# Two-layer graph convolution with added nearest-neighbour edges, residual and layer norm

A Trainium2 kernel in raw Bass, and a series of changes to it. Each change is traced through the code, then its result is given.

SP streams the 16 by 16 blocks of the adjacency matrix through a ring of SBUF slots, while VectorE adds them into row sums and scales `xs` by the inverse roots. PE accumulates stage-1 products for block `b` in PSUM bank `b % YB`, and the products listed in `two` are formed later in banks 2 and 3 from rounded and remainder halves. The first layer's result `y` then passes through `W1`, a leaky ReLU and squared norms, and eight groups of eight tiles are scored to find each row's four nearest neighbours. A tail applies the second layer with the neighbour terms, `W2`, the residual and the layer norm. Regions such as `R1` and `R2` are reused between stages, and counted semaphores order the engines.

## The inputs

The reference program's inputs, by name, type and shape:

~~~text
x: float32 [8192, 128]
adj: float32 [8192, 8192]
L0_gnn_W1: float32 [128, 128]
L0_gnn_b1: float32 [128]
L0_gnn_W2: float32 [128, 128]
L0_gnn_b2: float32 [128]
~~~

## The kernel

This version passes the check below. Parts that the changes do not touch are left out, as marked.

~~~python
import itertools
import numpy as np
import concourse.bass as bass
from concourse import mybir
from contextlib import ExitStack
F32 = mybir.dt.float32
F32R = mybir.dt.float32r
U32 = mybir.dt.uint32
ALU = mybir.AluOpType
ACT = mybir.ActivationFunctionType
AX = mybir.AxisListType.X
N, D, P = 8192, 128, 128
T = N // P
BC = 512
B = N // BC
TB = BC // P
KNN, TOP = 4, 8
GT = 8
G = T // GT
HB = 9
EC = 2 * BC
NE = N // EC
SQH = B // 2
SLOTS_A, SLOTS_B = 14, 4
SLOTS_2, SLOTS_X = 6, 2
SLOTS_Y = {16: 2 * B // 4, 17: 3 * B // 4}
STREAM_END = 12
ORDER_2 = (0, B - 1, B - 2) + tuple(range(1, B - 2))
YB = 7
DEFER = (0, 1, 2, 3, 4, 4, 3, 2, 2, 1, 0, 0, 0, 0, 0, 0)
AHEAD = 3
RAW_T = 6
BY_POOL = 2
LIGHTS, HEAVIES = range(HB), range(HB, B)
LAST = (G - 1) * GT // TB
FIN = (0, 1, 2, 9, 3, 10, 4, 11, 5, 12, 6, 7, 13, 8, 14, 15)
FIN_AT = (27, 33, 39, 46, 52, 58, 65, 71, 77, 84, 90, 96, 103, 109, 116, 129)
SLOT = TB * BC
PT = 2
PIECE = PT * BC
PIECES = GT // PT
RAW, SPLIT = 3, 2
LN_EPS, D2_EPS, SLOPE = 1e-5, 1e-10, 0.1
C_ID, C_WIN = 0, P
WIN = P + 2 * (SQH - 1)
C_E = C_WIN + WIN
C_MASK = C_E + SQH * P
C_ALL = C_MASK + 2
def constants():
# ... lines 50 to 56 left out
    return c
def held(b):
    return range(b - DEFER[b], b)
def plan_ab():
    loads, products, closed = [], [], {}
    for b in range(B):
        keep = [q for q in range(b + 1, B) if b in held(q)]
        low = list(range(b))
        high = [q for q in range(b + 1, B) if q not in keep]
        order = []
        while low or high:
            more_high = len(high) * (len(order) + 1) > 0 and len(high) >= len(low)
            order.append((high if more_high else low).pop(0))
        order += keep[::-1] + [b]
        loads.append(order)
    for b in range(B):
        on_arrival = [q for q in loads[b] if q < b]
        ahead = sum(q < b - 1 for q in loads[b][:AHEAD + 1])
        late = [] if b == 0 else [(b - 1, b - 1)] + [(r, b - 1) for r in reversed(held(b - 1))]
        products.append([(b, q) for q in on_arrival[:ahead]] + late + [(b, q) for q in on_arrival[ahead:]])
    products.append([(B - 1, B - 1)] + [(r, B - 1) for r in held(B - 1)])
    two = [(b, q) for b in ORDER_2 for q in range(b + 1, B) if b not in held(q)]
    return loads, products, two
def plan_tail():
    quads = [(HB, h) for h in range(LAST)]
    quads += [(b, h) for b in LIGHTS for h in range(LAST, B)]
    quads += [(HB, h) for h in range(LAST, B)]
    quads += [(b, h) for b in HEAVIES[1:] for h in range(B)]
    return quads
def build(nc, x, at, W1, b1, W2, b2, consts, out, xs_dram, xh_dram, xl_dram, acc_dram):
    loads, products, two = plan_ab()
    one = [(b, q) for b in range(B) for q in loads[b]]
    n_one = len(one)
    tail = plan_tail()
    load_at = {bq: n for n, bq in enumerate(one)}
    flat = [bq for part_ in products for bq in part_]
    prod_at = {bq: n + 1 for n, bq in enumerate(flat)}
    closed = {b: max(prod_at[bq] for bq in flat if bq[0] == b) for b in range(B)}
    def left(n):
        b, q = one[n]
        if (b, q) not in prod_at:
            return n + 2
        return n + 3 if q < b else B * (q + 1) + AHEAD + 4
    n_slots = SLOTS_A + SLOTS_X + len(SLOTS_Y)
    slot_of, turn_of, before_of, now = [], [], [], [None] * n_slots
    uses = [0] * n_slots
    def next_slot(n, may):
        def free_at(k):
            if now[k] is None:
                return n_one + SLOTS_B + 1 if SLOTS_A <= k < SLOTS_A + SLOTS_X else -1
            return left(now[k]) if now[k] < n_one else now[k] + 3
        return min((free_at(k), k) for k in may)[1]
    for n in range(n_one + len(two)):
        if n < n_one - STREAM_END:
            k = next_slot(n, [*range(SLOTS_A), *(k for k, b in SLOTS_Y.items() if left(n) <= B * (b + 1))])
        elif n < n_one:
            k = next_slot(n, range(SLOTS_2))
        else:
            k = next_slot(n, [*range(SLOTS_B), *range(SLOTS_A, SLOTS_A + SLOTS_X)])
        slot_of.append(k)
        before_of.append(now[k])
        uses[k] += 1
        turn_of.append(16 * uses[k])
        now[k] = n
    last_in = {}
# ... lines 122 to 124 left out
    with ctx:
        top_of = {"next": -(-nc.sbuf_base // 64) * 64}
        def sb(name, shape, dt=F32, at=None):
            if at is None:
                at = top_of["next"]
                top_of["next"] += -(-int(np.prod(shape[1:])) * 4 // 64) * 64
            top_of[name] = at
            return nc.alloc_sbuf_tensor_at(name, shape, dt, offset=at)
        def sem(name):
            return ctx.enter_context(nc.semaphore(name))
# ... lines 135 to 182 left out
        def cut(n):
            at_[0] += n
            return R2[:, at_[0] - n:at_[0]]
# ... lines 186 to 201 left out
        def half_of_xs(part, q):
            if q >= B - 2:
                return x_last[:, q - (B - 2), part]
            return (xsh, xsl)[part][:, q * TB:(q + 1) * TB]
# ... lines 206 to 210 left out
        def low_tile(t):
            return xsl[:, t] if t < (G - 2) * GT else xsh[:, t + GT]
# ... lines 213 to 216 left out
        def cut1(n):
            bt[0] += n
            return R1[:, bt[0] - n:bt[0]]
# ... lines 220 to 226 left out
        def cut2(n):
            ct[0] += n
            return small[:, ct[0] - n:ct[0]]
# ... lines 230 to 232 left out
        PS = ctx.enter_context(nc.psum_tensor("PS", [P, 8, BC], F32))
# ... lines 234 to 250 left out
        al_ok = sem("al_ok")
        y_ok = sem("y_ok")
        zraw = sem("zraw")
        zn_ok = sem("zn_ok")
# ... lines 255 to 281 left out
        s_acc_in = sem("s_acc_in")
        ld_b = [sem(f"ld_b{s}") for s in range(RAW)]
        prodb = sem("prodb")
        flushed = sem("flushed")
        s_split = sem("s_split")
        s_xs = [sem(f"s_xs{k}") for k in range(2)]
        ld_t = [sem(f"ld_t{k}") for k in range(RAW_T)]
        rounded = sem("rounded")
        rest = sem("rest")
        idx_ok = sem("idx_ok")
        xgh_ok = sem("xgh_ok")
        d2_ok = sem("d2_ok")
        xg_scaled = sem("xg_scaled")
        rnd_t = sem("rnd_t")
        al_pool = sem("al_pool")
        al_dve = sem("al_dve")
        prod_t = sem("prod_t")
        light_ok = sem("light_ok")
        s_gx = [sem(f"s_gx{k}") for k in range(2)]
        wt_ok = sem("wt_ok")
        gs_ok = sem("gs_ok")
        u_ok = sem("u_ok")
        yf_light = sem("yf_light")
        yf_heavy = sem("yf_heavy")
        v_ok = sem("v_ok")
# ... lines 307 to 311 left out
        block = ctx.enter_context(nc.Block())
        class Link:
            def __init__(self, eng, own, base):
                self.eng, self.own, self.base, self.n = eng, own, base, 0
            def __call__(self, ins):
                self.n += 1
                ins.then_inc(self.own, 1)
                self.eng.wait_ge(self.own, self.base + self.n)
        def hold(eng):
            eng.sem_inc(gate, 1)
        def bcast(ap, n):
            return ap.unsqueeze(len(ap.shape)).to_broadcast(list(ap.shape) + [n])
        def newton(link, r, root, y0, a, y1):
            link(nc.vector.reciprocal(y0, root))
            link(nc.vector.tensor_tensor(a, y0, y0, ALU.mult))
            link(nc.vector.tensor_tensor(a, a, r, ALU.mult))
            link(nc.vector.tensor_scalar(a, a, -0.5, 1.5, ALU.mult, ALU.add))
            link(nc.vector.tensor_tensor(y1, y0, a, ALU.mult))
        blocks2 = list(ORDER_2)
        ends = list(itertools.accumulate(sum(r == b for r, q in two) for b in blocks2))
        halves = range(1, B)
        last_quad = {}
        def free_of_stage_1(eng, k):
            m = last_in[k]
            eng.wait_ge(rows_added, (B - 1) * (m // B) + max(m % B, 1))
            if one[m] in prod_at:
                eng.wait_ge(prod1, prod_at[one[m]])
        for n, (b, q) in enumerate(two):
            last_quad[b] = n + 1
        CHA, CHN, CHB = 2, 2, 8
        def is_seeded(first, j, c):
            return c % 2 == 0 and not (first and j == 0)
        def is_first(n):
            return isinstance(n, int) and n == 0
        n_light = [sum(b in LIGHTS for b in FIN[:f + 1]) for f in range(B)]
        n_heavy = [f + 1 - n_light[f] for f in range(B)]
        plain = [h >= LAST for b, h in tail]
        halved = [u for u in range(len(tail)) if not plain[u]]
        place_of = {u: n for n, u in enumerate(halved)}
        def wait_rest(eng, u):
            if place_of[u] < BY_POOL:
                eng.wait_ge(al_pool, place_of[u] + 1)
            else:
                eng.wait_ge(al_dve, place_of[u] - BY_POOL + 1)
        def wait_halves_free(eng, u):
            if place_of[u] >= 2:
                eng.wait_ge(prod_t, halved[place_of[u] - 2] + 1)
        def wait_yf(eng, f):
            if FIN[f] in LIGHTS:
                eng.wait_ge(yf_light, n_light[f])
            else:
                eng.wait_ge(yf_heavy, n_heavy[f])
        LATE, GAP, NP = 2, 4, HB * PIECES
        early, late = (HB - LATE) * PIECES, LATE * PIECES
        turn = [[[] for _ in range(NE)] for _ in range(GT)]
        for k in range(late):
            at_k = (2 * k + 1) * NE // late
            turn[at_k // NE][at_k % NE].append((2, early + k))
        for k in range(early):
            at_k = 2 * NE + GAP + ((k + 1) * ((GT - 2) * NE - GAP) - 1) // early
            turn[at_k // NE][at_k % NE].append((1, k))
        turn_last = [[[bk for bk in cell if bk[0] == 2] for cell in row] for row in turn]
        for k in range(NP):
            at_k = 2 * NE + GAP + ((k + 1) * ((GT - 2) * NE - GAP) - 1) // NP
            turn_last[at_k // NE][at_k % NE].append((1, k))
        def is_last(g):
            return isinstance(g, int) and g == G - 1
        def pieces_at(g, j, c):
            table = turn_last if isinstance(g, int) and g == G - 1 else turn
            return [(back, k) for back, k in table[j][c] if not isinstance(g, int) or g >= back]
        def has_next(g, back, k):
            return not (isinstance(g, int) and g == G - 1 and back == 1 and k == NP - 1)
        @block.sync
        def _(sp):
# ... lines 386 to 393 left out
            for n, (b, q) in enumerate(one + two):
# ... lines 395 to 397 left out
                elif m is None and SLOTS_A <= slot_of[n] < SLOTS_A + SLOTS_X:
                    sp.wait_ge(prod1, len(flat))
                    sp.wait_ge(xl_ok, len(halves))
                elif m is not None:
                    sp.wait_ge(rows_added, (B - 1) * (m // B) + max(m % B, 1))
# ... lines 403 to 405 left out
                if n < n_one and n % B == B // 2:
                    tiles = slice(n // B * TB, (n // B + 1) * TB)
                    sp.dma_start(xs[:, tiles], x[:, tiles]).then_inc(s_x[n // B], 16)
            sp.wait_ge(prod2, len(two))
            sp.wait_ge(y_ok, B)
            sp.dma_start(xg, x[:, 0:GT]).then_inc(s_xn, 16)
            def group_loads(g, first):
# ... lines 413 to 432 left out
            def load_t(u):
                b, h = tail[u]
                if u >= RAW_T and plain[u - RAW_T]:
                    sp.wait_ge(prod_t, u - RAW_T + 1)
                elif u >= RAW_T:
                    wait_rest(sp, u - RAW_T)
                sp.dma_start(raw_t[u % RAW_T], at[b, h]).then_inc(ld_t[u % RAW_T], 16)
            def load_xs(g):
                low = g if g < G - 2 else G - 1
                sp.dma_start(xsh[:, g * GT:(g + 1) * GT].bitcast(F32), xh_dram[g]).then_inc(s_xs[g >= 2], 16)
                dst = (xsl if g < G - 2 else xsh)[:, low * GT:(low + 1) * GT].bitcast(F32)
                sp.dma_start(dst, xl_dram[g]).then_inc(s_xs[g >= 2], 16)
# ... lines 445 to 456 left out
            load_t(5)
            for u in range(RAW_T, len(tail)):
                load_t(u)
                if u == LAST - 2:
# ... lines 461 to 464 left out
        def _(pe):
            pe.wait_ge(const_ok, 1)
            started = [0] * B
            def product(b, q):
                n = load_at[b, q]
                first = started[b] == 0
                started[b] += 1
                pe.wait_ge(ld_a[slot_of[n]], turn_of[n])
                pe.wait_ge(xs_ok, q + 1)
                if first and b >= YB:
                    pe.wait_ge(y_saved, b - YB + 1)
                for k in range(TB):
                    i = pe.matmul(PS[:, b % YB], xs[:, q * TB + k], slots_a[slot_of[n]][:, k],
                                  start=first and k == 0, stop=prod_at[b, q] == closed[b] and k == TB - 1)
                i.then_inc(prod1, 1)
            for b in range(B):
                for r, q in products[b]:
                    product(r, q)
                pe.wait_ge(part_ok, b + 1)
                if b >= 1:
                    pe.wait_ge(sums_read, b)
                for j in range(TB):
                    i = pe.matmul(PS[:, YB, j:j + 1], part[:, j * P:(j + 1) * P], ones[:, :], start=True, stop=True)
                i.then_inc(summed, 1)
            for r, q in products[B]:
                product(r, q)
            def z_raw(pi):
                b = blocks2[pi]
                pe.wait_ge(y_ok, pi + 1)
                if pi >= 1:
                    pe.wait_ge(zn_ok, pi)
                for j in range(TB):
                    i = pe.matmul(PS[:, 4, j * P:(j + 1) * P], y[:, j * P:(j + 1) * P], w1[:, :],
                                  start=True, stop=True)
                i.then_inc(zraw, 1)
            def z_transposed(pi):
                pe.wait_ge(zn_ok, pi + 1)
                if pi >= 1:
                    pe.wait_ge(zl_ok, pi)
                    pe.wait_ge(z2_ok, pi)
                for j in range(TB):
                    i = pe.transpose(PS[:, 5, j * P:(j + 1) * P], zn[:, j], ident[:, :])
                i.then_inc(zt, 1)
            def squares(pi):
                b = blocks2[pi]
                k = b % SQH
                pe.wait_ge(z2_ok, pi + 1)
                pe.matmul(PS[:, 6 + b // SQH], window[:, 2 * (SQH - 1 - k):2 * (SQH - 1 - k) + P], z2,
                          start=b in (0, B - 1), stop=b in (SQH - 1, B - 3)).then_inc(sqs, 1)
            pe.wait_ge(y_saved, B - 2)
            pe.wait_ge(sums_read, B)
            n = 0
            for pi, b in enumerate(blocks2):
                if pi >= 2:
                    pe.wait_ge(y_ok, pi - 1)
                qs = [q for r, q in two if r == b]
                for q in qs:
                    pe.wait_ge(xl_ok, q)
                    pe.wait_ge(rnd_2, n + 1)
                    for k in range(TB):
                        pe.matmul(PS[:, 2 + pi % 2], half_of_xs(0, q)[:, k], ah_2[n % 2][:, k],
                                  start=q == qs[0] and k == 0, stop=False)
                        pe.matmul(PS[:, 2 + pi % 2], half_of_xs(1, q)[:, k], ah_2[n % 2][:, k],
                                  start=False, stop=False)
                    pe.wait_ge(al_ok, n + 1)
                    for k in range(TB):
                        i = pe.matmul(PS[:, 2 + pi % 2], half_of_xs(0, q)[:, k], al_2[n % 2][:, k],
                                      start=False, stop=q == qs[-1] and k == TB - 1)
                    i.then_inc(prod2, 1)
                    n += 1
                if pi >= 1:
# ... lines 536 to 540 left out
            def scores(g, j, c, first):
# ... lines 542 to 554 left out
                for h in range(2):
                    cc = 2 * c + h
                    bank = PS[:, 2 * (c % 2) + h]
                    cols = slice(cc * BC, (cc + 1) * BC)
                    pe.matmul(bank, zst[:, par, 0], zh[:, cols], start=not on_seed, stop=False, skip_group_check=True)
                    pe.matmul(bank, zst[:, par, 0], zl[:, cols], start=False, stop=False, skip_group_check=True)
# ... lines 561 to 591 left out
            def second_half(g, k):
                ib, p, s = k // PIECES, k % PIECES, k % SPLIT
                pe.wait_ge(rest, NP * g + k + 1)
                for kk in range(PT):
                    i = pe.matmul(PS[:, 4 + ib % 3], xgh[:, p * PT + kk], al[:, s, kk], start=False,
                                  stop=p == PIECES - 1 and kk == PT - 1)
                i.then_inc(prodb, 1)
# ... lines 599 to 624 left out
            def quad(u):
# ... lines 626 to 633 left out
                if plain[u]:
# ... lines 635 to 640 left out
                    return
                pe.wait_ge(*((s_xs[0], 64) if h < 4 else (s_xs[1], 32 * (G - 3))))
                n = place_of[u]
                pe.wait_ge(rnd_t, n + 1)
# ... lines 645 to 652 left out
            def gathered(f):
                light = FIN[f] in LIGHTS
                bank = PS[:, 4 + f % 2] if light else PS[:, (FIN[f] - HB) % 2]
                if f >= 2:
                    wait_yf(pe, f - 2)
# ... lines 658 to 662 left out
            def times_w2(f):
                wait_yf(pe, f)
                if f >= 2:
                    pe.wait_ge(var_ok, f - 1)
                for j in range(TB):
                    i = pe.matmul(PS[:, 6 + f % 2, j * P:(j + 1) * P], yf[f % 2][:, j * P:(j + 1) * P], w2[:, :],
                                  start=True, stop=True)
                i.then_inc(v_ok, 1)
            for u in range(len(tail)):
                quad(u)
                for f in range(B):
# ... lines 674 to 676 left out
                        times_w2(f)
            times_w2(B - 1)
        @block.scalar
        def _(act):
            saved = 0
            def high_half(q):
                act.wait_ge(xs_ok, q + 1)
                if q < B - 2:
                    free_of_stage_1(act, SLOTS_2 + q // TB)
                else:
                    act.wait_ge(part_ok, B)
                act.activation(half_of_xs(0, q), xs[:, q * TB:(q + 1) * TB], ACT.Copy).then_inc(xh_ok, 1)
            for b in range(B):
                if b == B - 1:
                    for q in halves[:-1]:
                        high_half(q)
                act.wait_ge(sums_read, b + 1)
                act.activation(tiny[:, 0, 0:TB], rowsum[:, b * TB:(b + 1) * TB], ACT.Sqrt).then_inc(root_ok, 1)
                if b == B - 1:
                    high_half(B - 1)
                while saved < B and all(q <= b for r, q in flat if r == saved):
                    act.wait_ge(prod1, closed[saved])
                    for k, first in SLOTS_Y.items():
                        if first == saved:
                            free_of_stage_1(act, k)
                    act.activation(R2[:, saved * BC:(saved + 1) * BC], PS[:, saved % YB], ACT.Copy)\
                       .then_inc(y_saved, 1)
                    saved += 1
                if b < B - 1:
                    act.wait_ge(xs_ok, b + 1)
            def z_squares(pi):
                b = blocks2[pi]
                act.wait_ge(zn_ok, pi + 1)
                for j in range(TB):
                    if pi + j:
                        act.wait_ge(sq_ok, TB * pi + j)
                    act.activation(junk, zn[:, j], ACT.Square,
                                   accum_out=sq[:, b * TB + j:b * TB + j + 1]).then_inc(sq_ok, 1)
            def z_split(pi):
                b = blocks2[pi]
                act.wait_ge(zt, pi + 1)
                act.activation(zh[:, b * BC:(b + 1) * BC], PS[:, 5], ACT.Copy)
                if pi >= 1:
                    act.wait_ge(sqs, pi)
                act.activation(z2, PS[:, 5], ACT.Square).then_inc(z2_ok, 1)
            def round_2(n):
                act.wait_ge(ld_a[slot_of[n_one + n]], turn_of[n_one + n])
                if n < 2:
                    free_of_stage_1(act, SLOTS_B + n)
                else:
                    act.wait_ge(prod2, n - 1)
                act.activation(ah_2[n % 2][:, :, :], slots_a[slot_of[n_one + n]], ACT.Copy).then_inc(rnd_2, 1)
            for n in range(len(two)):
                round_2(n)
                for pi in range(B):
                    if pi >= 2 and n == min(ends[pi] + 1, len(two) - 1):
                        z_split(pi - 2)
                    if pi >= 1 and n == min(ends[pi] + 2, len(two) - 1):
                        z_squares(pi - 1)
            def s_of_distances(g):
                act.wait_ge(dist_ok, g + 1)
                act.activation(dist, dist, ACT.Sqrt).then_inc(act3, 1)
                act.wait_ge(act3, g + 1)
                act.activation(near, dist, ACT.Exp, scale=-0.5).then_inc(near_ok, 1)
            def root_of_sums(g):
                act.wait_ge(r2_ok, g + 1)
                act.activation(tiny[:, 1], tiny[:, 0], ACT.Sqrt).then_inc(root2_ok, 1)
            def round_piece(g, k):
                turns = (NP // RAW) * g + k // RAW + 1
                n, k = NP * g + k, k % NP
                act.wait_ge(ld_b[k % RAW], 16 * turns)
                if not (isinstance(g, int) and n < SPLIT):
                    act.wait_ge(prodb, n - SPLIT + 1)
                act.activation(ah[:, k % SPLIT], raw[k % RAW], ACT.Copy).then_inc(rounded, 1)
            def flush_unit(g, ib):
                act.wait_ge(prodb, PIECES * (HB * g + ib + 1))
                if not (isinstance(g, int) and g == 0 and ib == 0):
                    act.wait_ge(s_acc, 16 * (HB * g + ib))
                act.activation(flush, PS[:, 4 + ib % 3], ACT.Copy).then_inc(flushed, 1)
            def copy_squares(i):
                act.wait_ge(y_ok, B)
                act.wait_ge(sq_rows, i + 1)
                act.activation(sq_row[:, i * EC:(i + 1) * EC],
                               PS[:, 2 * (i % 2):2 * (i % 2) + 2].rearrange("p b c -> p (b c)"),
                               ACT.Copy).then_inc(sq_row_ok, 1)
            def seed(i):
                act.activation(PS[:, 0:2].rearrange("p b c -> p (b c)"), sq_row[:, i * EC:(i + 1) * EC],
                               ACT.Copy).then_inc(seeded, 1)
            def group_act(g):
                first = isinstance(g, int) and g == 0
                for j in range(GT):
                    for c in range(NE):
                        if c == 0 and not (first and j < 2):
                            act.wait_ge(placed, GT * g + j - 1)
                        if c == 0 and first and j == 0:
                            act.wait_ge(prod2, len(two))
                            act.wait_ge(xl_ok, len(halves))
                        if c == 0 and first and j == 1:
                            act.wait_ge(sqs, B)
# ... lines 776 to 780 left out
                            for i in range(NE // 2):
                                copy_squares(i)
                            act.wait_ge(sq_row_ok, NE // 2)
                            seed(0)
                        if c % 2 == 0 and not (first and j == 0) and (c < NE - 2 or not (is_last(g) and j == GT - 1)):
                            act.wait_ge(copied, NE * (GT * g + j) + c + 1)
                            seed((c // 2 + 1) % (NE // 2))
                        if first and (j, c) == (0, 0):
                            z_split(B - 2)
                            z_squares(B - 1)
                        if first and (j, c) == (0, 1):
                            z_split(B - 1)
                        if not first and (j, c) == (1, 0):
                            s_of_distances(g - 1)
                        if not first and (j, c) == (1, 4):
                            root_of_sums(g - 1)
                        for back, k in pieces_at(g, j, c):
                            if has_next(g, back, k):
                                round_piece(g - back, k + 1)
                            if k % PIECES == 0 and not (isinstance(g, int) and g == back and k == 0):
                                flush_unit(*((g - back, k // PIECES - 1) if k else (g - back - 1, HB - 1)))
            group_act(0)
            round_piece(0, 0)
            for g in (1, 2):
                group_act(g)
            with act.Fori(3, G - 1) as g:
                group_act(g)
# ... lines 808 to 810 left out
            def round_t(u):
                act.wait_ge(ld_t[u % RAW_T], 16 * (u // RAW_T + 1))
                wait_halves_free(act, u)
                act.activation(ah_t[place_of[u] % 2][:, :, :], raw_t[u % RAW_T], ACT.Copy).then_inc(rnd_t, 1)
            def load_xb(f):
                if f >= 2:
                    act.wait_ge(out_ok, f - 1)
                act.dma_start(xb[f % 2], x[:, FIN[f] * TB:(FIN[f] + 1) * TB]).then_inc(s_xb[f % 2], 16)
            def weigh(f, j):
                act.wait_ge(s_gx[f % 2], 16 * TB * KNN * (f // 2 + 1))
                t = FIN[f] * TB + j
                for m in range(KNN):
                    i = act.activation(gx[f % 2][:, j, m], gx[f % 2][:, j, m], ACT.Copy, scale=sval[:, t, m:m + 1])
                i.then_inc(wt_ok, 1)
            def heavy_y(f):
                act.wait_ge(u_ok, f + 1)
                if f >= 2:
                    act.wait_ge(v_ok, f - 1)
                act.activation(yf[f % 2], PS[:, (FIN[f] - HB) % 2], ACT.Copy).then_inc(yf_heavy, 1)
            def root_var(f):
                act.wait_ge(var_ok, f + 1)
                act.activation(rstd[f % 2], mv[f % 2][:, :, 1], ACT.Sqrt).then_inc(std_ok, 1)
            def store(f):
                act.wait_ge(out_ok, f + 1)
                act.dma_start(out[:, FIN[f] * TB:(FIN[f] + 1) * TB], res[f % 2]).then_inc(s_out[f % 2], 16)
            for u in range(len(tail)):
                if not plain[u]:
                    round_t(u)
# ... lines 839 to 860 left out
        def _(pool):
            def stationary(g, j, first):
                if not (first and j < 2):
                    pool.wait_ge(gram, NE * (GT * g + j - 1))
                    hold(pool)
                t = (GT * g + j) * P
                pool.tensor_copy(zst[:, j % 2, 0], zh[:, bass.ds(t, P)]).then_inc(st_ok, 1)
                pool.tensor_copy(zst[:, j % 2, 1], zl[:, bass.ds(t, P)]).then_inc(st_ok, 1)
            def add_unit(g, ib):
                pool.wait_ge(flushed, HB * g + ib + 1)
                hold(pool)
                if is_first(g):
                    pool.dma_start(acc_dram[ib], flush).then_inc(s_acc, 16)
                else:
                    pool.dma_start(acc_dram[ib], flush, accum_op=ALU.add).then_inc(s_acc, 16)
            def rest_of_piece(g, k):
                n, k = NP * g + k, k % NP
                pool.wait_ge(rounded, n + 1)
                pool.tensor_tensor(al[:, k % SPLIT], raw[k % RAW], ah[:, k % SPLIT].bitcast(F32), ALU.subtract)\
                    .then_inc(rest, 1)
            def scale_xg(g):
                pool.wait_ge(s_xn, 16 * (g + 1))
                hold(pool)
                pool.wait_ge(d2_ok, g + 1)
                hold(pool)
                pool.tensor_tensor(xg, xg, bcast(tiny[:, 4], D), ALU.mult).then_inc(xg_scaled, 1)
            def high_of_xg(g):
                if not is_first(g):
# ... lines 889 to 895 left out
            def low_of_xg(g):
                pool.wait_ge(xgh_ok, g + 1)
                pool.tensor_tensor(xgl[:, :, :], xg, xgh[:, :, :].bitcast(F32), ALU.subtract).then_inc(xg_ok, 1)
# ... lines 899 to 948 left out
        def _(v):
# ... lines 950 to 952 left out
            v.wait_ge(s_const, 16 * 8)
            link(v.tensor_copy(sel[:, :, :].rearrange("p k m -> p (k m)"), e_raw))
            v.sem_inc(const_ok, 1)
            def add_quad(b, i):
                n = B * b + i
                if i == 1:
                    v.wait_ge(ld_a[slot_of[n - 1]], turn_of[n - 1])
                else:
                    v.wait_ge(rows_added, (B - 1) * b + i - 1)
                v.wait_ge(ld_a[slot_of[n]], turn_of[n])
                other = slots_a[slot_of[n - 1]] if i == 1 else total.rearrange("p (k c) -> p k c", c=BC)
                v.tensor_tensor(total.rearrange("p (k c) -> p k c", c=BC), other, slots_a[slot_of[n]], ALU.add)\
                 .then_inc(rows_added, 1)
            def add_tiles(b):
                v.wait_ge(rows_added, (B - 1) * (b + 1))
                link(v.tensor_tensor(half, total[:, 0:2 * BC], total[:, 2 * BC:4 * BC], ALU.add))
                v.tensor_tensor(part, half[:, 0:BC], half[:, BC:2 * BC], ALU.add).then_inc(part_ok, 1)
            def read_sums(b):
                v.wait_ge(summed, b + 1)
                v.tensor_copy(rowsum[:, b * TB:(b + 1) * TB], PS[:, YB, 0:TB]).then_inc(sums_read, 1)
            def scale_xs(b):
                cols = slice(b * TB, (b + 1) * TB)
                v.wait_ge(sums_read, b + 1)
                v.wait_ge(root_ok, b + 1)
                newton(link, rowsum[:, cols], tiny[:, 0, 0:TB], tiny[:, 1, 0:TB], tiny[:, 2, 0:TB], dsc[:, cols])
                v.wait_ge(s_x[b], 16)
                v.tensor_tensor(xs[:, cols], xs[:, cols], bcast(dsc[:, cols], D), ALU.mult).then_inc(xs_ok, 1)
            for b in range(B):
                for i in range(1, B):
                    add_quad(b, i)
                    if b >= 1 and i == 1:
                        read_sums(b - 1)
                    if b >= 1 and i == 2:
                        scale_xs(b - 1)
                add_tiles(b)
            def low_half(q):
                v.wait_ge(xh_ok, q)
                if q < B - 2:
                    free_of_stage_1(v, SLOTS_2 + B // TB + q // TB)
                v.tensor_tensor(half_of_xs(1, q), xs[:, q * TB:(q + 1) * TB], half_of_xs(0, q).bitcast(F32),
                                ALU.subtract).then_inc(xl_ok, 1)
            for q in halves[:-1]:
                low_half(q)
            read_sums(B - 1)
            scale_xs(B - 1)
            low_half(B - 1)
            def make_y(pi):
                b = blocks2[pi]
                v.wait_ge(y_saved, b + 1)
                if pi >= 1:
                    v.wait_ge(zraw, pi)
                cols = R2[:, b * BC:(b + 1) * BC]
                if b == B - 1:
                    v.tensor_copy(y, cols).then_inc(y_ok, 1)
                else:
                    v.wait_ge(prod2, last_quad[b])
                    v.tensor_tensor(y, cols, PS[:, 2 + pi % 2], ALU.add).then_inc(y_ok, 1)
            def make_z(pi):
                b = blocks2[pi]
                v.wait_ge(zraw, pi + 1)
                if pi >= 1:
                    v.wait_ge(zt, pi)
                    v.wait_ge(sq_ok, TB * pi)
                for j in range(TB):
                    t = b * TB + j
                    i = v.scalar_tensor_tensor(zn[:, j], PS[:, 4, j * P:(j + 1) * P], dsc[:, t:t + 1], b1r[:, :],
                                               ALU.mult, ALU.add)
                link(i)
                v.scalar_tensor_tensor(zn, zn, SLOPE, zn, ALU.mult, ALU.max).then_inc(zn_ok, 1)
            def make_zl(pi):
                b = blocks2[pi]
                cols = slice(b * BC, (b + 1) * BC)
                v.wait_ge(z2_ok, pi + 1)
                v.tensor_tensor(zl[:, cols], PS[:, 5], zh[:, cols].bitcast(F32), ALU.subtract).then_inc(zl_ok, 1)
            def rest_2(n):
                v.wait_ge(rnd_2, n + 1)
                if n < 2:
                    v.wait_ge(prod1, len(flat))
                else:
                    v.wait_ge(prod2, n - 1)
                v.tensor_tensor(al_2[n % 2][:, :, :], slots_a[slot_of[n_one + n]], ah_2[n % 2][:, :, :].bitcast(F32),
                                ALU.subtract).then_inc(al_ok, 1)
            def squares_split(h):
                v.wait_ge(sqs, SQH + 2 if h == 0 else B)
                link(v.tensor_copy(sqn[:, h], PS[:, 6 + h]))
                link(v.tensor_tensor(spare, PS[:, 6 + h], sqn[:, h].bitcast(F32), ALU.subtract))
                link(v.tensor_scalar(spare, spare, masks[:, 1:2], None, ALU.mult))
                link(v.scalar_tensor_tensor(sqn[:, h], sqn[:, h].bitcast(F32), masks[:, 0:1], spare, ALU.mult, ALU.add))
                v.sem_inc(sqn_ok, 1)
            for n in range(len(two)):
                rest_2(n)
                for pi in range(B):
                    if n == min(ends[pi] + 1, len(two) - 1):
                        make_y(pi)
                        if pi >= 1:
                            make_z(pi - 1)
                        if pi >= 2:
                            make_zl(pi - 2)
                        if blocks2[pi] == B - 5:
                            squares_split(0)
            make_z(B - 1)
            make_zl(B - 2)
            make_zl(B - 1)
            squares_split(1)
            K3 = GT + CHA + CHB
            def base3(g):
                return K3 * g - (0 if is_first(g) else CHA + CHB)
            def find(g, j):
                before = 0 if is_first(g) else CHA if j == 0 else CHA + CHB
                between = 0 if is_first(g) or j else CHN
                v.wait_ge(copied, NE * (GT * g + j + 1))
                hold(v)
                v.max(top[:, j], score[j % 2]).then_inc(dve3, 1)
                v.wait_ge(dve3, base3(g) + before + j + 1)
                hold(v)
                if between:
                    near_sums(g - 1, Link(v, dve3, base3(g) + CHA + 1))
                    hold(v)
                v.max_index(place[:, j], top[:, j], score[j % 2]).then_inc(placed, 1)
            def chain_a(g):
                lk = Link(v, dve3, base3(g + 1))
                v.wait_ge(placed, GT * (g + 1))
                lk(v.tensor_scalar(dist, top[:, :, 0:KNN], -2.0, None, ALU.mult))
                lk(v.tensor_tensor(dist, dist, bcast(sq[:, bass.ds(g * GT, GT)], KNN), ALU.add))
                assert lk.n == CHA
                v.tensor_scalar(dist, dist, 0.0, D2_EPS, ALU.max, ALU.add).then_inc(dist_ok, 1)
                hold(v)
                v.tensor_copy(sidx[:, bass.ds(g * GT, GT)], place[:, :, 0:KNN]).then_inc(idx_ok, 1)
                v.wait_ge(idx_ok, g + 1)
                hold(v)
            def chain_b(g, behind):
                lk = Link(v, dve3, base3(g + 1) + CHA + behind + CHN)
                scale_of_rows(g, lk)
                v.sem_inc(d2_ok, 1)
                assert lk.n == CHB - CHN
            def near_sums(g, lk):
                tiles = bass.ds(g * GT, GT)
                v.wait_ge(near_ok, g + 1)
                lk(v.tensor_reduce(tiny[:, 2], near, AX, ALU.add))
                v.tensor_tensor(tiny[:, 0], tiny[:, 2], rowsum[:, tiles], ALU.add).then_inc(r2_ok, 1)
                v.wait_ge(r2_ok, g + 1)
                hold(v)
                lk(v.tensor_copy(sval[:, tiles], near))
# ... lines 1096 to 1104 left out
            def scale_last_xg(g):
                v.wait_ge(s_xn, 16 * (g + 1))
                v.tensor_tensor(xg, xg, bcast(tiny[:, 4], D), ALU.mult).then_inc(xg_ok, 1)
            def group_dve(g):
                if not is_first(g):
                    chain_a(g - 1)
                find(g, 0)
                if not is_first(g):
                    chain_b(g - 1, 1)
                for j in range(1, GT):
                    find(g, j)
# ... lines 1116 to 1119 left out
            def rest_t(u):
                n = place_of[u]
                v.wait_ge(rnd_t, n + 1)
                wait_halves_free(v, u)
                for k in range(TB):
                    i = v.tensor_tensor(al_t[n % 2][:, k], raw_t[u % RAW_T][:, k], ah_t[n % 2][:, k].bitcast(F32),
                                        ALU.subtract)
                i.then_inc(al_dve, 1)
            def light_sum(b):
                v.wait_ge(prod_t, tail.index((b, B - 1)) + 1)
                v.wait_ge(s_acc_in, 16)
                cols = acc[:, b * BC:(b + 1) * BC]
                v.tensor_tensor(cols, cols, PS[:, 2 + b % 2], ALU.add).then_inc(light_ok, 1)
            def neighbours(f):
                v.wait_ge(wt_ok, TB * (f + 1))
                lt(v.tensor_tensor(gx[f % 2][:, :, 0:2], gx[f % 2][:, :, 0:2], gx[f % 2][:, :, 2:4], ALU.add))
                if f >= 2:
                    v.wait_ge(u_ok, f - 1)
                v.tensor_tensor(gs[f % 2], gx[f % 2][:, :, 0], gx[f % 2][:, :, 1], ALU.add).then_inc(gs_ok, 1)
            def light_y(f):
                v.wait_ge(u_ok, f + 1)
                v.wait_ge(light_ok, FIN[f] + 1)
                if f >= 2:
                    v.wait_ge(v_ok, f - 1)
                v.tensor_tensor(yf[f % 2], PS[:, 4 + f % 2], acc[:, FIN[f] * BC:(FIN[f] + 1) * BC], ALU.add)\
                 .then_inc(yf_light, 1)
            def add_bias(f):
                v.wait_ge(s_xb[f % 2], 16 * (f // 2 + 1))
                lt(v.tensor_tensor(xb[f % 2], xb[f % 2], b2r[:, :].unsqueeze(1).to_broadcast([P, TB, D]), ALU.add))
            def residual(f):
                v.wait_ge(v_ok, f + 1)
                for j in range(TB):
                    t = FIN[f] * TB + j
                    i = v.scalar_tensor_tensor(xb[f % 2][:, j], PS[:, 6 + f % 2, j * P:(j + 1) * P], d2s[:, t:t + 1],
                                               xb[f % 2][:, j], ALU.mult, ALU.add)
                lt(i)
            def moments(f):
                for j in range(TB):
                    i = v.bn_stats(stats[f % 2][:, j], xb[f % 2][:, j])
                lt(i)
                for j in range(TB):
                    i = v.bn_aggr(mv[f % 2][:, j], stats[f % 2][:, j])
                lt(i)
                v.tensor_scalar(mv[f % 2][:, :, 1], mv[f % 2][:, :, 1], LN_EPS, None, ALU.add).then_inc(var_ok, 1)
            def normalize(f):
                v.wait_ge(std_ok, f + 1)
# ... lines 1166 to 1202 left out
def kernel(x, adj, L0_gnn_W1, L0_gnn_b1, L0_gnn_W2, L0_gnn_b2):
# ... lines 1204 to 1214 left out
    ins = {k: nc.dram_tensor(k, a.shape, F32, kind="ExternalInput").ap() for k, a in arrays.items()}
    out = nc.dram_tensor("out", (P, T, D), F32, kind="ExternalOutput").ap()
    xs_dram = nc.dram_tensor("xs_dram", (N, D), F32, kind="Internal").ap()
    xh_dram, xl_dram = (nc.dram_tensor(n, (G, P, GT, D), F32, kind="Internal").ap() for n in ("xh_dram", "xl_dram"))
    acc_dram = nc.dram_tensor("acc_dram", (HB, P, BC), F32, kind="Internal").ap()
# ... lines 1220 to 1223 left out
~~~

## The check

Each version is built for the chip and then run in the instruction-level simulator with its race detector on. The run must end, and the outputs must be finite and agree with the reference within bounds. A version can fail by a data race (a PSUM bank conflict among them), a semaphore race, a deadlock, NaN or inf, wrong values, a read of memory that it has not written, or a refusal by the build. The simulator fills memory that was never written with NaN and refuses most reads of bytes that still belong to an earlier tile.

## Change 1, to the kernel above

~~~diff
--- before.py
+++ after.py
@@ -25,7 +25,8 @@
 SLOTS_2, SLOTS_X = 6, 2
 SLOTS_Y = {16: 2 * B // 4, 17: 3 * B // 4}
 STREAM_END = 12
-ORDER_2 = (0, B - 1, B - 2) + tuple(range(1, B - 2))
+ORDER_2 = (B - 1, B - 2, 0) + tuple(range(1, B - 2))
+PUT_OFF = (B - 2, B - 1)
 YB = 7
 DEFER = (0, 1, 2, 3, 4, 4, 3, 2, 2, 1, 0, 0, 0, 0, 0, 0)
 AHEAD = 3
@@ -70,12 +71,13 @@
         order += keep[::-1] + [b]
         loads.append(order)
     for b in range(B):
-        on_arrival = [q for q in loads[b] if q < b]
-        ahead = sum(q < b - 1 for q in loads[b][:AHEAD + 1])
+        on_arrival = [q for q in loads[b] if q < b and not (b in PUT_OFF and q)]
+        ahead = sum(q < b - 1 and q in on_arrival for q in loads[b][:AHEAD + 1])
         late = [] if b == 0 else [(b - 1, b - 1)] + [(r, b - 1) for r in reversed(held(b - 1))]
         products.append([(b, q) for q in on_arrival[:ahead]] + late + [(b, q) for q in on_arrival[ahead:]])
-    products.append([(B - 1, B - 1)] + [(r, B - 1) for r in held(B - 1)])
-    two = [(b, q) for b in ORDER_2 for q in range(b + 1, B) if b not in held(q)]
+    two = [(b, q) for b in ORDER_2 for q in range(1, b + (b == B - 1)) if b in PUT_OFF]
+    two += [(b, q) for b in ORDER_2 for q in range(b + 1, B) if b not in held(q)]
+    two.sort(key=lambda bq: ORDER_2.index(bq[0]))
     return loads, products, two
 def plan_tail():
     quads = [(HB, h) for h in range(LAST)]
@@ -486,8 +488,6 @@
                 for j in range(TB):
                     i = pe.matmul(PS[:, YB, j:j + 1], part[:, j * P:(j + 1) * P], ones[:, :], start=True, stop=True)
                 i.then_inc(summed, 1)
-            for r, q in products[B]:
-                product(r, q)
             def z_raw(pi):
                 b = blocks2[pi]
                 pe.wait_ge(y_ok, pi + 1)
@@ -686,14 +686,15 @@
                 else:
                     act.wait_ge(part_ok, B)
                 act.activation(half_of_xs(0, q), xs[:, q * TB:(q + 1) * TB], ACT.Copy).then_inc(xh_ok, 1)
+            def root_of_block(b):
+                act.wait_ge(sums_read, b + 1)
+                act.activation(tiny[:, 0, 0:TB], rowsum[:, b * TB:(b + 1) * TB], ACT.Sqrt).then_inc(root_ok, 1)
             for b in range(B):
                 if b == B - 1:
                     for q in halves[:-1]:
                         high_half(q)
-                act.wait_ge(sums_read, b + 1)
-                act.activation(tiny[:, 0, 0:TB], rowsum[:, b * TB:(b + 1) * TB], ACT.Sqrt).then_inc(root_ok, 1)
-                if b == B - 1:
-                    high_half(B - 1)
+                else:
+                    root_of_block(b)
                 while saved < B and all(q <= b for r, q in flat if r == saved):
                     act.wait_ge(prod1, closed[saved])
                     for k, first in SLOTS_Y.items():
@@ -728,6 +729,9 @@
                 act.activation(ah_2[n % 2][:, :, :], slots_a[slot_of[n_one + n]], ACT.Copy).then_inc(rnd_2, 1)
             for n in range(len(two)):
                 round_2(n)
+                if n == 1:
+                    root_of_block(B - 1)
+                    high_half(B - 1)
                 for pi in range(B):
                     if pi >= 2 and n == min(ends[pi] + 1, len(two) - 1):
                         z_split(pi - 2)
@@ -993,20 +997,14 @@
                                 ALU.subtract).then_inc(xl_ok, 1)
             for q in halves[:-1]:
                 low_half(q)
-            read_sums(B - 1)
-            scale_xs(B - 1)
-            low_half(B - 1)
             def make_y(pi):
                 b = blocks2[pi]
                 v.wait_ge(y_saved, b + 1)
                 if pi >= 1:
                     v.wait_ge(zraw, pi)
                 cols = R2[:, b * BC:(b + 1) * BC]
-                if b == B - 1:
-                    v.tensor_copy(y, cols).then_inc(y_ok, 1)
-                else:
-                    v.wait_ge(prod2, last_quad[b])
-                    v.tensor_tensor(y, cols, PS[:, 2 + pi % 2], ALU.add).then_inc(y_ok, 1)
+                v.wait_ge(prod2, last_quad[b])
+                v.tensor_tensor(y, cols, PS[:, 2 + pi % 2], ALU.add).then_inc(y_ok, 1)
             def make_z(pi):
                 b = blocks2[pi]
                 v.wait_ge(zraw, pi + 1)
@@ -1041,6 +1039,10 @@
                 v.sem_inc(sqn_ok, 1)
             for n in range(len(two)):
                 rest_2(n)
+                if n == 1:
+                    read_sums(B - 1)
+                    scale_xs(B - 1)
+                    low_half(B - 1)
                 for pi in range(B):
                     if n == min(ends[pi] + 1, len(two) - 1):
                         make_y(pi)
~~~

The change moves most products of blocks `B - 2` and `B - 1` into `two`, drops `products[B]`, reorders `ORDER_2`, and runs the last block's sums, scaling and halves after `rest_2(1)`. Two things are to be checked: whether `al_2` written by `rest_2(0)` and `rest_2(1)` shares no bytes still needed by the last block, and whether PE's `sums_read` wait is reached without a cycle among the engines.

For `n < 2`, `rest_2` guards its write of `al_2` with `v.wait_ge(prod1, len(flat))`, now 130: the wait for the last stage-1 reader of `xs`. So `al_2` takes over bytes of `xs`. SP guards its `SLOTS_X` loads with that count and also with `sp.wait_ge(xl_ok, len(halves))`, since `low_half` reads `xs` too.

VectorE issues `add_tiles(B - 1)`, `low_half(1)` to `low_half(14)`, then `rest_2(0)`. Its `rnd_2` wait leads through ScalarE back to `act.wait_ge(part_ok, B)`, raised before `low_half(1)`; `prod1` comes from products that wait on no `xl_ok`. The `link` waits inside `scale_xs(B - 1)` now come after `rest_2(1)`. No semaphore orders the reads in `low_half(1)` to `low_half(14)` before the write of `al_2`. VectorE's queue is strict FIFO, but the detector does not take that queue order for synchronization between VectorE's own conflicting accesses.

PE's `sums_read` wait can be met: `read_sums(B - 1)` follows `rest_2(1)`, which needs `rnd_2` at 2 and `prod1` at 130, neither of which waits for a stage-2 product. The data race decides.

Verdict: it fails with a data race.

Result: the version failed with a data race.

~~~text
RaceCondition: Single-core race (core 0)
WRITE(al_20_79) without proper synchronization with prior op READ(R1_49) which is DVE instruction #380, but this WRITE is only synchronized with DVE instructions through #379.
Prior Instruction I-16714 : DVE TensorTensor wait:S[rows_added]>=217 out=[dt.float32r@xsl_76_set+512:[[8192, 128], [1, 512]]] in=[dt.float32@R1_49_set+512:[[16384, 128], [1, 512]], dt.float32@xsh_75_set+512:[[8192, 128], [1, 512]]] op=AluOpType.subtract  update:S[xl_ok]++1
Current Instruction I-16755 : DVE TensorTensor wait:S[prod1]>=130 out=[dt.float32r@al_20_79_set:[[2048, 128], [1, 2048]]] in=[dt.float32@ring_51_set+4096:[[8192, 128], [1, 2048]], dt.float32@ah_20_77_set:[[2048, 128], [1, 2048]]] op=AluOpType.subtract  update:S[al_ok]++1
~~~

## Change 2, to the kernel above

~~~diff
--- before.py
+++ after.py
@@ -512,7 +512,6 @@
                 pe.matmul(PS[:, 6 + b // SQH], window[:, 2 * (SQH - 1 - k):2 * (SQH - 1 - k) + P], z2,
                           start=b in (0, B - 1), stop=b in (SQH - 1, B - 3)).then_inc(sqs, 1)
             pe.wait_ge(y_saved, B - 2)
-            pe.wait_ge(sums_read, B)
             n = 0
             for pi, b in enumerate(blocks2):
                 if pi >= 2:
~~~

The change removes PE's wait for `sums_read` to reach `B` before the loop over `blocks2`. Two things are to be checked: whether `read_sums(B - 1)` is ordered before the first write of `squares` to bank `YB` of `PS`, and whether the waits left on `y_saved`, `xl_ok`, `rnd_2` and `al_ok` order the matmuls into banks 2 and 3 after those banks' earlier readers.

`squares` writes bank `6 + b // SQH`, so bank `YB`, number 7, is first written for block 15, which `ORDER_2` puts at `pi` = 1. That call waits for `z2_ok` at 2 from `z_split(1)`, which waits for `zt` at 2 from `z_transposed(1)`, which waits for `zn_ok` at 2 from `make_z(1)`. VectorE issues `make_z(1)` after `scale_xs(B - 1)`, whose `v.wait_ge(sums_read, b + 1)` asks for 16, the increment of `read_sums(B - 1)`. The read of bank 7 is therefore complete before the write.

Stage 1 puts block `b` in bank `b % YB`, so banks 2 and 3 last held blocks 9 and 10. ScalarE saves blocks in order, and `pe.wait_ge(y_saved, B - 2)` covers blocks 0 to 13. Later reuse waits `pe.wait_ge(y_ok, pi - 1)`, the read by `make_y(pi - 2)` of the same bank. `xl_ok`, `rnd_2` and `al_ok` cover the operands. While `read_sums(B - 1)` can still be reading bank 7, stage 2 writes no bank, since PE's first `rnd_2` wait needs `round_2(0)`, which ScalarE issues after its own wait for `sums_read` at 16, so the two never meet in a bank.

Verdict: it passes the check.

Result: the version passed the check.

## Change 3, to the kernel above

~~~diff
--- before.py
+++ after.py
@@ -25,7 +25,8 @@
 SLOTS_2, SLOTS_X = 6, 2
 SLOTS_Y = {16: 2 * B // 4, 17: 3 * B // 4}
 STREAM_END = 12
-ORDER_2 = (0, B - 1, B - 2) + tuple(range(1, B - 2))
+ORDER_2 = (B - 1, B - 2, 0) + tuple(range(1, B - 2))
+PUT_OFF = (B - 2, B - 1)
 YB = 7
 DEFER = (0, 1, 2, 3, 4, 4, 3, 2, 2, 1, 0, 0, 0, 0, 0, 0)
 AHEAD = 3
@@ -70,12 +71,14 @@
         order += keep[::-1] + [b]
         loads.append(order)
     for b in range(B):
-        on_arrival = [q for q in loads[b] if q < b]
-        ahead = sum(q < b - 1 for q in loads[b][:AHEAD + 1])
+        on_arrival = [q for q in loads[b] if q < b and not (b in PUT_OFF and q)]
+        ahead = sum(q < b - 1 and q in on_arrival for q in loads[b][:AHEAD + 1])
         late = [] if b == 0 else [(b - 1, b - 1)] + [(r, b - 1) for r in reversed(held(b - 1))]
         products.append([(b, q) for q in on_arrival[:ahead]] + late + [(b, q) for q in on_arrival[ahead:]])
     products.append([(B - 1, B - 1)] + [(r, B - 1) for r in held(B - 1)])
-    two = [(b, q) for b in ORDER_2 for q in range(b + 1, B) if b not in held(q)]
+    two = [(b, q) for b in ORDER_2 for q in range(1, b) if b in PUT_OFF]
+    two += [(b, q) for b in ORDER_2 for q in range(b + 1, B) if b not in held(q)]
+    two.sort(key=lambda bq: ORDER_2.index(bq[0]))
     return loads, products, two
 def plan_tail():
     quads = [(HB, h) for h in range(LAST)]
@@ -1002,11 +1005,8 @@
                 if pi >= 1:
                     v.wait_ge(zraw, pi)
                 cols = R2[:, b * BC:(b + 1) * BC]
-                if b == B - 1:
-                    v.tensor_copy(y, cols).then_inc(y_ok, 1)
-                else:
-                    v.wait_ge(prod2, last_quad[b])
-                    v.tensor_tensor(y, cols, PS[:, 2 + pi % 2], ALU.add).then_inc(y_ok, 1)
+                v.wait_ge(prod2, last_quad[b])
+                v.tensor_tensor(y, cols, PS[:, 2 + pi % 2], ALU.add).then_inc(y_ok, 1)
             def make_z(pi):
                 b = blocks2[pi]
                 v.wait_ge(zraw, pi + 1)
~~~

The change moves the products of blocks `B - 2` and `B - 1` with `1 <= q < b` from `products` to `two`, puts those blocks first in `ORDER_2`, and makes `make_y` always add `PS`. Two things are to be checked: whether each `(b, q)` is in exactly one of `flat` and `two`, and whether the new `ORDER_2` keeps the `start` flags and `sqs` counts of `squares` right.

For `b` below 14, `flat` keeps every `q < b`, the diagonal and the pairs in `held`. For 14 and 15, `on_arrival` keeps only `q` = 0, and the diagonals come from `late` and `products[B]`. The 27 removed pairs, (14, 1..13) and (15, 1..14), are exactly what `range(1, b)` adds to `two`. `flat` falls from 158 to 131 and `two` rises from 98 to 125; together they make 256, each pair once. Each moved `q` is at least 1, so `halves` holds its two halves. Block 15 now has 14 products in `two`, so `last_quad[15]` exists and adding `PS` is right.

The order is now 15, 14, 0, 1 to 13. Bank 7 sees 15 first and 13 last, bank 6 sees 0 first and 7 last, matching `start=b in (0, B - 1), stop=b in (SQH - 1, B - 3)`. Bank 7 is now written at `pi` = 0, after `pe.wait_ge(sums_read, B)`. `squares_split(0)` waits for `SQH + 2` = 10 squares: 15, 14 and 0 to 7, which completes bank 6.

Verdict: it passes the check.

Result: the version passed the check.

## Change 4, on top of change 3

~~~diff
--- before.py
+++ after.py
@@ -71,8 +71,8 @@
         order += keep[::-1] + [b]
         loads.append(order)
     for b in range(B):
-        on_arrival = [q for q in loads[b] if q < b and not (b in PUT_OFF and q)]
-        ahead = sum(q < b - 1 and q in on_arrival for q in loads[b][:AHEAD + 1])
+        on_arrival = [q for q in loads[b] if q < b]
+        ahead = sum(q < b - 1 for q in loads[b][:AHEAD + 1])
         late = [] if b == 0 else [(b - 1, b - 1)] + [(r, b - 1) for r in reversed(held(b - 1))]
         products.append([(b, q) for q in on_arrival[:ahead]] + late + [(b, q) for q in on_arrival[ahead:]])
     products.append([(B - 1, B - 1)] + [(r, B - 1) for r in held(B - 1)])
~~~

The change restores the unfiltered `on_arrival` and `ahead` in `plan_ab`, while `two`, `PUT_OFF` and `make_y` stay as they are. Two things are to be checked: whether every product of blocks `B - 2` and `B - 1` enters `y` exactly once through `R2` and `PS`, and whether `prod_at`, `closed` and `left` give slot reuse that agrees with the waits on `prod1`.

`on_arrival` now holds every `q < b` for all blocks, so `flat` has 158 entries again, among them (14, 1..13) and (15, 1..14). `two` still begins with `range(1, b)` for each `b in PUT_OFF`, which lists the same 27 pairs. It has 125 entries, so the lists hold 283 pairs for a matrix of 256 blocks. ScalarE copies the stage-1 sum of a block from `PS[:, saved % YB]` to `R2`; PE forms the products of `two` in bank `2 + pi % 2`; `make_y` adds the two. In block 14 the terms `q` = 1 to 13 enter `y` twice and in block 15 the terms 1 to 14, while 0 and the diagonal enter once.

`prod_at`, `closed` and `left` are computed from that same `flat`, and PE issues all 158 products, `products[B]` included, so `prod1` reaches each awaited count. Slot reuse is ordered and nothing stalls.

The 1024 rows of blocks 14 and 15 leave the first layer with nearly doubled sums, and their `z` and neighbour distances follow. The values are wrong.

Verdict: it gives wrong values.

Result: the version gave wrong values.

~~~text
output 0 (8192, 128): relative error 2.053e-02 (under 2e-2 is asked for); farthest at (7216, 31): -0.8306148052215576 for -0.6094664931297302
~~~

## Change 5, on top of change 3

~~~diff
--- before.py
+++ after.py
@@ -75,8 +75,7 @@
         ahead = sum(q < b - 1 and q in on_arrival for q in loads[b][:AHEAD + 1])
         late = [] if b == 0 else [(b - 1, b - 1)] + [(r, b - 1) for r in reversed(held(b - 1))]
         products.append([(b, q) for q in on_arrival[:ahead]] + late + [(b, q) for q in on_arrival[ahead:]])
-    products.append([(B - 1, B - 1)] + [(r, B - 1) for r in held(B - 1)])
-    two = [(b, q) for b in ORDER_2 for q in range(1, b) if b in PUT_OFF]
+    two = [(b, q) for b in ORDER_2 for q in range(1, b + (b == B - 1)) if b in PUT_OFF]
     two += [(b, q) for b in ORDER_2 for q in range(b + 1, B) if b not in held(q)]
     two.sort(key=lambda bq: ORDER_2.index(bq[0]))
     return loads, products, two
@@ -489,8 +488,6 @@
                 for j in range(TB):
                     i = pe.matmul(PS[:, YB, j:j + 1], part[:, j * P:(j + 1) * P], ones[:, :], start=True, stop=True)
                 i.then_inc(summed, 1)
-            for r, q in products[B]:
-                product(r, q)
             def z_raw(pi):
                 b = blocks2[pi]
                 pe.wait_ge(y_ok, pi + 1)
@@ -512,6 +509,7 @@
                 b = blocks2[pi]
                 k = b % SQH
                 pe.wait_ge(z2_ok, pi + 1)
+                pe.wait_ge(sums_read, B)
                 pe.matmul(PS[:, 6 + b // SQH], window[:, 2 * (SQH - 1 - k):2 * (SQH - 1 - k) + P], z2,
                           start=b in (0, B - 1), stop=b in (SQH - 1, B - 3)).then_inc(sqs, 1)
             pe.wait_ge(y_saved, B - 2)
@@ -689,14 +687,15 @@
                 else:
                     act.wait_ge(part_ok, B)
                 act.activation(half_of_xs(0, q), xs[:, q * TB:(q + 1) * TB], ACT.Copy).then_inc(xh_ok, 1)
+            def root_of_block(b):
+                act.wait_ge(sums_read, b + 1)
+                act.activation(tiny[:, 0, 0:TB], rowsum[:, b * TB:(b + 1) * TB], ACT.Sqrt).then_inc(root_ok, 1)
             for b in range(B):
                 if b == B - 1:
                     for q in halves[:-1]:
                         high_half(q)
-                act.wait_ge(sums_read, b + 1)
-                act.activation(tiny[:, 0, 0:TB], rowsum[:, b * TB:(b + 1) * TB], ACT.Sqrt).then_inc(root_ok, 1)
-                if b == B - 1:
-                    high_half(B - 1)
+                else:
+                    root_of_block(b)
                 while saved < B and all(q <= b for r, q in flat if r == saved):
                     act.wait_ge(prod1, closed[saved])
                     for k, first in SLOTS_Y.items():
@@ -731,6 +730,9 @@
                 act.activation(ah_2[n % 2][:, :, :], slots_a[slot_of[n_one + n]], ACT.Copy).then_inc(rnd_2, 1)
             for n in range(len(two)):
                 round_2(n)
+                if n == 1:
+                    root_of_block(B - 1)
+                    high_half(B - 1)
                 for pi in range(B):
                     if pi >= 2 and n == min(ends[pi] + 1, len(two) - 1):
                         z_split(pi - 2)
@@ -996,9 +998,6 @@
                                 ALU.subtract).then_inc(xl_ok, 1)
             for q in halves[:-1]:
                 low_half(q)
-            read_sums(B - 1)
-            scale_xs(B - 1)
-            low_half(B - 1)
             def make_y(pi):
                 b = blocks2[pi]
                 v.wait_ge(y_saved, b + 1)
@@ -1041,6 +1040,10 @@
                 v.sem_inc(sqn_ok, 1)
             for n in range(len(two)):
                 rest_2(n)
+                if n == 1:
+                    read_sums(B - 1)
+                    scale_xs(B - 1)
+                    low_half(B - 1)
                 for pi in range(B):
                     if n == min(ends[pi] + 1, len(two) - 1):
                         make_y(pi)
~~~

The change moves product `(B - 1, B - 1)` into `two`, drops `products[B]`, runs the last block's sums, scaling and halves after the second piece of `two`, and adds a `sums_read` wait in `squares`. Two things are to be checked: whether `rest_2(0)` and `rest_2(1)` write `al_2` over no live bytes, and whether PE's `sums_read` waits can be met by `read_sums(B - 1)` at its new place.

Moving (15, 15) takes `flat` from 131 to 130. `rest_2(0)` and `rest_2(1)` write `al_2` after `v.wait_ge(prod1, len(flat))`, the release of the `xs` bytes that stage-1 products read, so `al_2` lies over `xs`. Those bytes have another reader: `low_half(q)` subtracts from `xs` on VectorE, and SP waits for `xl_ok` besides `prod1` before loading the `SLOTS_X` slots.

In the version it starts from, `scale_xs(B - 1)` ran its `link` waits between `low_half(14)` and `rest_2(0)`. Here `rest_2(0)` follows `low_half(14)` directly. Its `rnd_2` wait reaches, through ScalarE's `act.wait_ge(part_ok, B)`, only as far as `add_tiles(B - 1)`, which precedes `low_half(1)`. The 130 products wait on no `xl_ok`. The reads in `low_half(1)` to `low_half(14)` are unordered against the write of `al_2`. VectorE's queue is strict FIFO, but the simulator's detector does not take that queue order for synchronization between VectorE's own conflicting accesses.

Both `sums_read` waits can be met: `read_sums(B - 1)` needs only `rest_2(1)` and `summed` at 16, neither of which waits for a stage-2 product. The data race remains.

Verdict: it fails with a data race.

Result: the version failed with a data race.

~~~text
RaceCondition: Single-core race (core 0)
WRITE(al_20_79) without proper synchronization with prior op READ(R1_49) which is DVE instruction #380, but this WRITE is only synchronized with DVE instructions through #379.
Prior Instruction I-16730 : DVE TensorTensor wait:S[rows_added]>=217 out=[dt.float32r@xsl_76_set+512:[[8192, 128], [1, 512]]] in=[dt.float32@R1_49_set+512:[[16384, 128], [1, 512]], dt.float32@xsh_75_set+512:[[8192, 128], [1, 512]]] op=AluOpType.subtract  update:S[xl_ok]++1
Current Instruction I-16771 : DVE TensorTensor wait:S[prod1]>=130 out=[dt.float32r@al_20_79_set:[[2048, 128], [1, 2048]]] in=[dt.float32@ring_51_set+4096:[[8192, 128], [1, 2048]], dt.float32@ah_20_77_set:[[2048, 128], [1, 2048]]] op=AluOpType.subtract  update:S[al_ok]++1
~~~
